# A change to a kernel

A Trainium2 kernel in raw Bass. Each change is traced through the code before it is run; then its result is given, and at the end why.

## The inputs

From the reference program:

~~~python
kernel_name = 'mk_perceiver_d2_seqx_r4_3369b1'
~~~

The reference program's inputs, by name, type and shape:

~~~text
x: float32 [2, 256, 256]
ctx_768: float32 [2, 4096, 192]
L0_xattn_Wq: float32 [256, 1024]
L0_xattn_Wk: float32 [192, 1024]
L0_xattn_Wv: float32 [192, 1024]
L0_xattn_Wo: float32 [1024, 256]
L0_xattn_bo: float32 [256]
L0_xattn_q_down: float32 [256, 32]
L0_xattn_q_up: float32 [32, 1024]
L0_xattn_q_alpha: float32 [1]
L0_xattn_k_down: float32 [192, 32]
L0_xattn_k_up: float32 [32, 1024]
L0_xattn_k_alpha: float32 [1]
L0_xattn_v_down: float32 [192, 32]
L0_xattn_v_up: float32 [32, 1024]
L0_xattn_v_alpha: float32 [1]
L0_xattn_o_down: float32 [1024, 32]
L0_xattn_o_up: float32 [32, 256]
L0_xattn_o_alpha: float32 [1]
L0_xattn_Wk_ipa: float32 [192, 1024]
L0_xattn_Wv_ipa: float32 [192, 1024]
L0_attn_W_in: float32 [1288, 256]
L0_attn_b_in: float32 [1288]
L0_attn_conv_w: float32 [768, 4]
L0_attn_conv_b: float32 [768]
L0_attn_dt_bias: float32 [8]
L0_attn_A_log: float32 [8]
L0_attn_D: float32 [8]
L0_attn_norm_w: float32 [512]
L0_attn_W_out: float32 [256, 512]
L0_attn_b_out: float32 [256]
L0_ffn_gate_w: float32 [8, 256]
L0_ffn_w_gate: float32 [8, 128, 256]
L0_ffn_w_up: float32 [8, 128, 256]
L0_ffn_w_down: float32 [8, 256, 128]
L1_xattn_Wq: float32 [256, 256]
L1_xattn_bq: float32 [256]
L1_xattn_Wk: float32 [192, 256]
L1_xattn_bk: float32 [256]
L1_xattn_Wv: float32 [192, 256]
L1_xattn_bv: float32 [256]
L1_xattn_Wo: float32 [256, 256]
L1_xattn_bo: float32 [256]
L1_xattn_ln_gamma: float32 [256]
L1_xattn_ln_beta: float32 [256]
L1_attn_w_q: float32 [256, 256]
L1_attn_w_k: float32 [256, 256]
L1_attn_w_v: float32 [256, 256]
L1_attn_w_o: float32 [256, 256]
L1_ffn_gate_w: float32 [8, 256]
L1_ffn_beta: float32 [8]
L1_ffn_gate_proj_w: float32 [8, 256, 512]
L1_ffn_up_proj_w: float32 [8, 256, 512]
L1_ffn_down_proj_w: float32 [8, 512, 256]
L1_ffn_shared_gate_w: float32 [1, 256, 512]
L1_ffn_shared_up_w: float32 [1, 256, 512]
L1_ffn_shared_down_w: float32 [1, 512, 256]
~~~

## The kernel

This version passes the check below. Parts that the changes do not touch are left out, as marked.

~~~python
# ... lines 1 to 3 stand in the diff
from concourse import mybir
from concourse.alu_op_type import AluOpType as ALU
F32 = mybir.dt.float32
F32R = mybir.dt.float32r
U32 = mybir.dt.uint32
ACT = mybir.ActivationFunctionType
AX = mybir.AxisListType.X
P = 128
B = 2
L = 256
# ... lines 14 to 19 left out
N = 4096
KT = N // P
LN_EPS = 1e-5
BANK = 512
class Core:
# ... lines 25 to 30 left out
        self.psum = ctx.enter_context(nc.psum_tensor("psum_banks", [P, 8, BANK], F32))
        self.context_parts = nc.dram_tensor("ctx_parts", (B, 3, P, N), F32, kind="Internal").ap()
    def sbuf(self, ctx, name, shape, dtype=F32, side=None):
        return ctx.enter_context(self.nc.sbuf_tensor(self.unused(name), shape, dtype, side=side or "left"))
    def sem(self, ctx, name, lasting=False):
        semaphore = (self.program if lasting else ctx).enter_context(self.nc.semaphore(self.unused(name)))
        if not lasting:
            assert semaphore.num not in self.counted, "a semaphore that hasn't been cleared since its last use"
            self.counted.add(semaphore.num)
        return semaphore
# ... lines 41 to 46 left out
            def _(pool):
                for first, last in zip(firsts, lasts):
                    pool.sem_clear(range(first, last + 1))
        self.counted.clear()
    def unused(self, name):
        self.names[name] = n = self.names.get(name, 0) + 1
        return name if n == 1 else f"{name}_{n}"
def broadcast_rows(ap, n):
    return ap.rearrange("(a n) -> a n", a=1).to_broadcast([n, ap.shape[0]])
# ... lines 56 to 62 left out
            def _(sp):
                sp.dma_start(core.x[:, :, :],
                             core.args["x"].rearrange("b (t p) d -> p (b t) d", p=P)).then_inc(x_in, 16)
                start_large(sp)
                sp.wait_ge(x_in, 16)
            @block.scalar
            def _(act):
                start_small(act)
            @block.gpsimd
            def _(pool):
                pool.memset(core.ident[:, :], 0.0).then_inc(zeroed, 1)
                pool.memset(core.ones[:, :], 1.0)
                pool.wait_ge(zeroed, 1)
                pool.affine_select(out=core.ident[:, :], in_=core.ident[:, :], compare_op=ALU.not_equal, fill=1.0,
                                   base=0, pattern=[[-1, P]], channel_multiplier=1)
def layernorm_transposed(core, xnT, tag, meanwhile=None, rows=None):
    nc, psum = core.nc, core.psum
    with ExitStack() as ctx:
# ... lines 81 to 92 left out
        with nc.Block() as block:
            @block.sync
            def _(sp):
                if meanwhile:
                    meanwhile(sp)
            @block.vector
            def _(dve):
# ... lines 100 to 108 left out
                for t in range(TT):
                    dve.tensor_scalar(xn[:, t, :], core.x[:, t, :], moments[:, t, 0:1], rstd[:, t:t + 1],
                                      ALU.subtract, ALU.mult).then_inc(xn_ready, 1)
# ... lines 112 to 114 left out
            def _(act):
                act.wait_ge(has_moments, TT + 1)
                act.activation(std[:, :], moments[:, :, 1], ACT.Sqrt, bias=eps[:, :]).then_inc(has_std, 1)
                act.wait_ge(transposed, TT)
                act.activation(xnT[:, 0, :], psum[:, 0, :], ACT.Copy)
            @block.tensor
            def _(pe):
                for t in range(TT):
                    pe.wait_ge(xn_ready, t + 1)
                    for c in range(DC):
                        last = pe.transpose(psum[:, c, t * P:(t + 1) * P], xn[:, t, c * P:(c + 1) * P],
                                            core.ident[:, :])
                    last.then_inc(transposed, 1)
# ... lines 128 to 134 left out
CHUNK = 512
CHUNKS = N // CHUNK
STEPS = KT // 2
# ... lines 138 to 169 left out
def l0_weights(core, w_parts, s, wk, wv, parts_stored):
    nc, psum = core.nc, core.psum
    wq, raw, up, down, alpha = s.wq, s.raw, s.up, s.down, s.alpha
    with ExitStack() as ctx:
# ... lines 174 to 183 left out
        with nc.Block() as block:
            @block.sync
            def _(sp):
                for i, w in enumerate((wk, wv)):
                    sp.wait_ge(lo_ready, 2 * i + 2)
                    sp.dma_start(w_parts[i], w[:, :, :].bitcast(F32)).then_inc(parts_stored, 16)
# ... lines 190 to 203 left out
            def _(dve):
                dve.wait_ge(*s.small_in)
                dve.tensor_scalar(alpha_r[:, :], alpha[:, :], 1.0 / RANK, None, ALU.mult).then_inc(alpha_ready, 1)
# ... lines 207 to 211 left out
                for j in range(12):
# ... lines 213 to 217 left out
                    dve.scalar_tensor_tensor(w, psum[:, 2 + j % 4, :], alpha_r[:, j // 4:j // 4 + 1], w,
                                             ALU.mult, ALU.add).then_inc(summed, 1)
            @block.gpsimd
            def _(pool):
                for j, n in enumerate("kv"):
                    out = wk if n == "k" else wv
                    for c in range(2):
                        pool.wait_ge(hi_ready, 2 * j + c + 1)
                        pool.tensor_tensor(out[:, 2 * c + 1, :], raw[n][:, c, :], out[:, 2 * c, :].bitcast(F32),
                                           ALU.subtract).then_inc(lo_ready, 1)
            @block.scalar
            def _(act):
                for j, n in enumerate("kv"):
                    out = wk if n == "k" else wv
                    for c in range(2):
                        act.wait_ge(summed, 4 * j + 2 * c + 2)
                        act.activation(out[:, 2 * c, :], raw[n][:, c, :], ACT.Copy).then_inc(hi_ready, 1)
def l0_queries(core, wq, xnT, qT, last, tokens):
    nc, psum = core.nc, core.psum
# ... lines 237 to 241 left out
            def _(sp):
                for dst, src in last.pairs:
                    sp.dma_start(dst, src).then_inc(last.arrived, 16)
                for step in range(tokens.SLOTS):
                    tokens.start(sp, step)
            @block.tensor
            def _(pe):
                for j in range(PAIRS):
                    if j >= 4:
                        pe.wait_ge(q_kept, j - 3)
                    for c in range(DC):
                        last = pe.matmul(psum[:, j % 4, :], wq[:, c, j * P:(j + 1) * P], xnT[:, c, :],
                                         start=c == 0, stop=c == DC - 1)
                    last.then_inc(q_done, 1)
            @block.vector
            def _(dve):
                for j in range(PAIRS):
                    dve.wait_ge(q_done, j + 1)
                    dve.tensor_copy(qT[:, j, :], psum[:, j % 4, :]).then_inc(q_kept, 1)
# ... lines 261 to 287 left out
def l0_last_weights_and_context(core, last, qT, p_ipaT, parts_stored, first_w, tokens, started, cA_hi, cA_lo, cB):
    nc, psum = core.nc, core.psum
    HK = H0 * IPA
    G, SLOTS, STEPS_C = tokens.G, tokens.SLOTS, tokens.STEPS
    tok, wA, wB = last.tok, last.wA, last.wB
    with ExitStack() as ctx:
# ... lines 294 to 309 left out
        s_done = core.sem(ctx, "s_ipa_done")
# ... lines 311 to 320 left out
            def _(sp):
                sp.wait_ge(parts_stored, 32)
                first_w.load_keys(sp, 0)
                first_w.load_values(sp, 0)
                first_w.load_keys(sp, 1)
                for i in range(started, STEPS_C):
                    if i >= SLOTS:
                        sp.wait_ge(turned, i - SLOTS + 1)
                    tokens.start(sp, i)
            @block.gpsimd
            def _(pool):
                pool.memset(k_block[:, :, :, :], 0.0).then_inc(consts, 1)
# ... lines 333 to 425 left out
            def _(act):
                for i in range(STEPS_C):
                    act.wait_ge(turned, i + 1)
                    act.activation(cA_hi[:, columns_of(i)], psum[:, 2 * (i % 2), :], ACT.Copy).then_inc(hi_ready, 1)
                    act.activation(cB[:, columns_of(i)], psum[:, 2 * (i % 2) + 1, :], ACT.Copy).then_inc(hi_ready, 1)
                    if i == 4:
                        act.wait_ge(soft, 2)
                        act.activation(e[:, :, :], s[:, :, :], ACT.Exp, scale=SCALE0).then_inc(e_ready, 1)
# ... lines 434 to 467 left out
class ContextLoads:
    G = 4
    SLOTS = 4
    STEPS = KT // G
    def __init__(self, core, ctx, b):
        self.core, self.b = core, b
        self.tok = core.sbuf(ctx, f"ctx_tok_b{b}", [P, self.SLOTS, self.G, 2 * P])
        self.arrived = [core.sem(ctx, f"ctx_arrived{i}_b{b}") for i in range(self.SLOTS)]
    def start(self, sp, step):
        rows = slice(step * self.G * P, (step + 1) * self.G * P)
        slot = step % self.SLOTS
# ... lines 479 to 509 left out
    for quad in range(1, UNITS // 2):
# ... lines 511 to 519 left out
def l0_attention(core, keep, late, first_w, cA_hi, cA_lo, cB, qT, p_ipaT):
    nc, psum = core.nc, core.psum
# ... lines 522 to 525 left out
    SLOTS = 4
# ... lines 527 to 536 left out
    with ExitStack() as ctx:
# ... lines 538 to 547 left out
        probs = core.sbuf(ctx, "probs", [P, SLOTS, 2, 2, L])
        sums = core.sbuf(ctx, "sums", [P, 2, 2, L])
        raw = core.sbuf(ctx, "raw_out", [P, 2, L])
        sem = lambda n: core.sem(ctx, n)
# ... lines 552 to 554 left out
        k_done, v_done = sem("k_done"), sem("v_done")
# ... lines 556 to 567 left out
        s_done = sem("scores_done")
        p_ready = sem("probs_ready")
        pv_done = sem("pv_done")
# ... lines 571 to 597 left out
        with nc.Block() as block:
# ... lines 599 to 659 left out
            def _(act):
                def prepare(piece, alone=False):
                    kind, bank = piece[0], bank_of(piece, alone)
# ... lines 663 to 666 left out
                    if kind == "values":
                        _, quad, c = piece
# ... lines 669 to 678 left out
                def weights(n, step):
                    bank = 4 + 2 * (step % 2)
# ... lines 681 to 684 left out
                    scores = psum[:, bank:bank + 2, :].rearrange("p h (k q) -> p h k q", q=L)
                    if step < STEPS - 1:
                        act.activation(probs[:, step % SLOTS, :, :, :], scores, ACT.Exp, scale=SCALE0).then_inc(p_ready, 1)
                    else:
                        act.activation(probs[:, step % SLOTS, :, 0, :], scores[:, :, 0, :], ACT.Exp, scale=SCALE0)
                        act.activation(probs[:, step % SLOTS, :, 1, :], scores[:, :, 1, :], ACT.Exp,
                                       scale=SCALE0, bias=last_bias[:, :]).then_inc(p_ready, 1)
# ... lines 692 to 694 left out
                def shift_banks(step):
                    m, bank = step // STEPS, 4 + 2 * (step % 2)
# ... lines 697 to 736 left out
            def _(dve):
# ... lines 738 to 745 left out
                def prepare(piece, alone=False):
                    kind, bank = piece[0], bank_of(piece, alone)
# ... lines 748 to 869 left out
            def _(pe):
# ... lines 871 to 880 left out
                def prepare(piece, alone=False):
                    kind, bank = piece[0], bank_of(piece, alone)
# ... lines 883 to 896 left out
                    if kind == "values":
                        _, quad, c = piece
# ... lines 899 to 944 left out
                def scores(m, step):
                    bank = 4 + 2 * (step % 2)
# ... lines 947 to 951 left out
                    for k, (part, queries) in enumerate(products):
                        for j in range(2):
                            kt = 2 * step + j
# ... lines 955 to 959 left out
                def weigh(n, step):
# ... lines 961 to 965 left out
                    for j in range(2):
                        kt = 2 * step + j
# ... lines 968 to 1067 left out
def l0_cross_attention(core, keep):
# ... lines 1069 to 1071 left out
    with ExitStack() as attention, ExitStack() as late:
        first_w = FirstWeights(core, attention, w_parts)
        cA_hi = core.sbuf(late, "cA_hi", [P, N], F32R, side="right")
        cA_lo = core.sbuf(late, "cA_lo", [P, N], F32R, side="right")
        cB = core.sbuf(late, "cB", [P, N], F32R, side="right")
# ... lines 1077 to 1100 left out
    nc, psum = core.nc, core.psum
# ... lines 1102 to 1106 left out
            def _(pe):
                for semaphore, count in loads:
                    pe.wait_ge(semaphore, count)
                for i, (src, dst) in enumerate(items):
                    if i >= 8:
                        pe.wait_ge(kept[i % 2], (i - 8) // 2 + 1)
                    rows, cols = src.shape
                    pe.transpose(psum[0:cols, i % 8, 0:rows], src, core.ident[0:rows, 0:rows]).then_inc(turned, 1)
            @block.scalar
            def _(act):
                for i, (src, dst) in enumerate(items):
                    if i % 2 == 0:
                        rows, cols = src.shape
                        act.wait_ge(turned, i + 1)
                        act.activation(dst, psum[0:cols, i % 8, 0:rows], ACT.Copy).then_inc(kept[0], 1)
            @block.vector
            def _(dve):
                for i, (src, dst) in enumerate(items):
                    if i % 2 == 1:
                        rows, cols = src.shape
                        dve.wait_ge(turned, i + 1)
                        dve.tensor_copy(dst, psum[0:cols, i % 8, 0:rows]).then_inc(kept[1], 1)
# ... lines 1129 to 1138 left out
        def _(sp):
            start(sp, 0)
        @block.scalar
        def _(act):
            start(act, 1)
# ... lines 1144 to 1147 left out
        def _(sp):
            for semaphore, count in loads:
                sp.wait_ge(semaphore, count)
# ... lines 1151 to 1153 left out
    nc, psum = core.nc, core.psum
# ... lines 1155 to 1173 left out
            def _(pool):
                pool.memset(xpad[:, :, :, 0:TAPS - 1], 0.0).then_inc(padded, 1)
# ... lines 1176 to 1239 left out
    nc, psum = core.nc, core.psum
# ... lines 1241 to 1324 left out
            def _(act):
                for u in range(UNITS):
                    act.wait_ge(gap_ready, 2 * u + 2)
                    if u >= 2:
                        act.wait_ge(mix_ready, u - 1)
                    act.activation(decay[:, u % 2, :], gap[:, u % 2, :], ACT.Exp).then_inc(decay_ready, 1)
# ... lines 1331 to 1357 left out
    nc, psum = core.nc, core.psum
# ... lines 1359 to 1373 left out
            def _(pool):
                pool.memset(eps[:, :], SSM_EPS).then_inc(biased, 1)
                for c in range(1, XT, 2):
                    pool.tensor_tensor(s.y[:, c, :], s.y[:, c, :], s.z[:, c, :], ALU.mult).then_inc(gated, 1)
                pool.tensor_tensor(core.x[:, :, :], core.x[:, :, :], s.b_out[:, None, :].to_broadcast([P, TT, D]),
                                   ALU.add).then_inc(biased, 1)
# ... lines 1380 to 1486 left out
def route(core, xnT, w, beta, top, weight, tag, sort=None):
    nc, psum = core.nc, core.psum
    with ExitStack() as ctx:
# ... lines 1490 to 1495 left out
        index = core.sbuf(ctx, tag + "_index", [P, TT, 8], U32)
# ... lines 1497 to 1512 left out
            def _(pool):
                pool.iota(number[:, :], pattern=[[1, EX]], base=0, channel_multiplier=0,
                          allow_small_or_imprecise_dtypes=True).then_inc(numbered, 1)
                if sort is not None:
                    sort_constants(pool, sort, numbered)
# ... lines 1518 to 1531 left out
            def _(act):
                act.wait_ge(logit_ready, 1)
                act.activation(e[:, :, :], logit[:, :, :], ACT.Exp, scale=-1.0).then_inc(exp_ready, 1)
# ... lines 1535 to 1601 left out
    nc, psum, a = core.nc, core.psum, core.args
# ... lines 1603 to 1631 left out
                def _(sp):
                    for dst, src in w_l1.pairs:
                        sp.dma_start(dst, src).then_inc(w_l1.arrived, 16)
# ... lines 1635 to 1672 left out
                def _(act):
                    for e in range(EX):
                        act.wait_ge(gate_done, e + 1)
                        if e >= 2:
                            act.wait_ge(hidden_ready, e - 1)
                        act.activation(act_gate[:, e % 2, :], psum[:, 2, :], ACT.Silu).then_inc(silu_ready, 1)
# ... lines 1679 to 1707 left out
RAW_SLOTS = 3
# ... lines 1709 to 1735 left out
    s.before = core.sbuf(ctx, "tokens_before", [P, P])
# ... lines 1737 to 1741 left out
    s.place = core.sbuf(ctx, "choice_place", [P, CHOICES, EX])
    s.own_place = core.sbuf(ctx, "choice_own_place", [P, CHOICES, EX])
    s.slot_f = core.sbuf(ctx, "choice_slot_f", [P, CHOICES])
    s.slot = core.sbuf(ctx, "choice_slot", [P, CHOICES], U32)
# ... lines 1746 to 1760 left out
def l1_mixture(core, s):
    nc, psum, a = core.nc, core.psum, core.args
    with ExitStack() as ctx:
# ... lines 1764 to 1785 left out
        sem = lambda n: core.sem(ctx, "moe1_" + n)
# ... lines 1787 to 1799 left out
        routed, _ = routed_weights(core)
# ... lines 1801 to 1816 left out
        with nc.Block() as block:
            @block.sync
            def _(sp):
                def fetch(i):
                    slot = (i + 1) % RAW_SLOTS
# ... lines 1822 to 1846 left out
            def _(pe):
# ... lines 1848 to 1855 left out
                def product(n, bank, which):
                    hi, lo = x_parts(n)
                    slot = lot(n) % 2
# ... lines 1859 to 1915 left out
            def _(act):
                def split(lot, part):
                    slot, raw = lot % 2, lot % RAW_SLOTS
# ... lines 1919 to 1959 left out
            def _(dve):
                def split(lot, part):
                    slot, raw = lot % 2, lot % RAW_SLOTS
                    dve.wait_ge(w_hi_ready, 3 * lot + part + 1)
                    dve.tensor_tensor(w_lo[:, slot, part, :, :], w_gu[:, raw, part, :, :],
                                      w_hi[:, slot, part, :, :].bitcast(F32), ALU.subtract).then_inc(w_lo_ready, 1)
# ... lines 1966 to 1981 left out
                def find_choices():
                    chosen = sort.sums[:, 0, PAD:, :].rearrange("p (k t) e -> p k t e", k=TOP)
                    dve.tensor_tensor(chosen, sort.index_f[:, :, :].rearrange("p t k -> p k t")[:, :, :, None].to_broadcast([P, TOP, TT, EX]),
                                      sort.number[:, None, None, :].to_broadcast([P, TOP, TT, EX]), ALU.is_equal).then_inc(sorting, 1)
# ... lines 1986 to 1989 left out
                def place_tiles():
                    dve.wait_ge(ranked, 1)
                    ends, counts = sort.ends, psum[:, 7, CHOICES * EX:(CHOICES + 1) * EX]
                    dve.tensor_tensor(sort.over[:, :, :], counts[:, :, None].to_broadcast([P, EX, TT]),
                                      sort.thresholds[:, None, :].to_broadcast([P, EX, TT]), ALU.is_gt).then_inc(sorting, 1)
# ... lines 1995 to 2000 left out
                def place_choices():
# ... lines 2002 to 2004 left out
                    dve.scalar_tensor_tensor(sort.place[:, :, :], starts[:, None, :].to_broadcast([P, CHOICES, EX]), float(P),
                                             ranks, ALU.mult, ALU.add).then_inc(sorting, 1)
                    dve.wait_ge(sorting, 10)
                    dve.tensor_tensor(sort.own_place[:, :, :], sort.place[:, :, :], sort.sums[:, 0, PAD:, :], ALU.mult).then_inc(sorting, 1)
# ... lines 2009 to 2011 left out
                    dve.tensor_copy(sort.slot[:, :], sort.slot_f[:, :]).then_inc(slots_ready, 1)
                def name_experts():
                    dve.tensor_tensor(sort.past[:, :, :], sort.ends[:, 3, None, PAD:].to_broadcast([P, ROUTED, EX]),
                                      sort.tile_number[:, :, None].to_broadcast([P, ROUTED, EX]), ALU.is_le).then_inc(sorting, 1)
# ... lines 2016 to 2019 left out
                def weigh_choices():
                    dve.tensor_tensor(sort.own_weight[:, :, :].rearrange("p (k t) e -> p k t e", k=TOP),
                                      sort.sums[:, 0, PAD:, :].rearrange("p (k t) e -> p k t e", k=TOP),
                                      sort.sigmoid[:, None, :, :].to_broadcast([P, TOP, TT, EX]), ALU.mult).then_inc(sorting, 1)
# ... lines 2024 to 2035 left out
                for n in range(TILES):
# ... lines 2037 to 2044 left out
                    dve.tensor_tensor(hidden[:, n % 2, :], silu[:, n % 2, :], psum[:, 2 + n % 2, :],
                                      ALU.mult).then_inc(hidden_ready, 1)
# ... lines 2047 to 2057 left out
                for t in range(TT):
                    dve.wait_ge(gathered[t], 16 * TOP)
                    for k in range(TOP):
# ... lines 2061 to 2063 left out
                        dve.scalar_tensor_tensor(core.x[:, t, :], picked[:, j, :], sort.weight[:, j:j + 1],
                                                 core.x[:, t, :], ALU.mult, ALU.add).then_inc(x_added, 1)
            @block.gpsimd
            def _(pool):
                def split_down(lot):
                    slot, raw = lot % 2, lot % RAW_SLOTS
# ... lines 2070 to 2081 left out
                for t in range(TT):
                    for k in range(TOP):
                        j = k * TT + t
                        pool.indirect_dma_start(picked[:, j, :], None, s.y_slots[:, :],
                                                bass.IndirectOffsetOnAxis(sort.slot[:, j:j + 1], 0)).then_inc(gathered[t], 16)
H1, HD1 = 16, 16
GROUP = 4
GROUPS = H1 // GROUP
GD = GROUP * HD1
# ... lines 2091 to 2094 left out
def l1x_queries(core, s, first):
    nc, psum = core.nc, core.psum
    with ExitStack() as ctx:
# ... lines 2098 to 2115 left out
        with nc.Block() as block:
            @block.sync
            def _(sp):
                for c in range(C_SLOTS):
                    load_context_parts(sp, core, 0, s.c, c)
                sp.wait_ge(s.arrived, 16 * len(s.pairs))
# ... lines 2122 to 2136 left out
            def _(pool):
                pool.memset(qn[:, :, :, 3, :], 0.0).then_inc(padded, 1)
            @block.vector
            def _(dve):
# ... lines 2141 to 2148 left out
                dve.tensor_scalar(norm[:, :], inv[:, :], SCALE1, None, ALU.mult).then_inc(inv_step, 1)
                dve.wait_ge(inv_step, 3)
                for t in range(TT):
                    dve.tensor_scalar(q_hi[:, t, :, :], s.Qp[:, t, :].rearrange("p (h d) -> p h d", d=HD1),
                                      norm[:, t:t + 1], None, ALU.mult).then_inc(q_hi_ready, 1)
                for t in range(TT):
                    dve.wait_ge(q_hi_ready, t + 1)
                    dve.tensor_copy(qn[:, t, :, 0:2, :],
                                    q_hi[:, t, :, None, :].bitcast(F32).to_broadcast([P, H1, 2, HD1])).then_inc(qn_ready, 1)
                    dve.scalar_tensor_tensor(qn[:, t, :, 2, :], s.Qp[:, t, :].rearrange("p (h d) -> p h d", d=HD1),
                                             norm[:, t:t + 1], q_hi[:, t, :, :].bitcast(F32), ALU.mult,
# ... lines 2160 to 2164 left out
            def _(act):
                for t in range(TT):
                    act.wait_ge(biased, t + 1)
                    act.activation(sq[:, t, :], s.Qp[:, t, :], ACT.Square, accum_out=ss[:, t:t + 1]).then_inc(squared, 1)
                act.wait_ge(squared, TT)
                act.activation(norm[:, :], ss[:, :], ACT.Sqrt).then_inc(norm_ready, 1)
                act.wait_ge(turned, 1)
                for pair in range(1, HEAD_PAIRS, 2):
                    act.activation(s.q_parts[:, pair, :], psum[:, pair, :], ACT.Copy)
def l1x_weights(core, s, first):
    nc = core.nc
    with ExitStack() as ctx:
        raw = first.raw
        hi = core.sem(ctx, "wkv1_hi")
        with nc.Block() as block:
            @block.sync
            def _(sp):
                with nc.allow_non_contiguous_dma(reason="vectors of a few hundred elements as columns"):
                    for dst, src in s.pairs:
                        sp.dma_start(dst, src).then_inc(s.arrived, 16)
            @block.scalar
            def _(act):
                act.wait_ge(first.arrived, 16 * len(first.pairs))
                for c in range(2):
                    act.activation(s.wkv[:, 2 * c, :], raw[:, c, :, :].rearrange("p k n -> p (k n)"),
                                   ACT.Copy).then_inc(hi, 1)
            @block.vector
            def _(dve):
                for c in range(2):
                    dve.wait_ge(hi, c + 1)
                    dve.tensor_tensor(s.wkv[:, 2 * c + 1, :], raw[:, c, :, :].rearrange("p k n -> p (k n)"),
# ... lines 2196 to 2215 stand in the diff
        norm = core.sbuf(ctx, "k1_norm", [P, KT])
        sem = lambda n: core.sem(ctx, n)
        k_done = sem("k1_done")
        k_hi = sem("k1_hi")
        k_lo = sem("k1_lo")
        squared = sem("k1_squared_ready")
        v_done = sem("v1_done")
        v_kept = sem("v1_kept")
        n_done = sem("k1_norms_done")
# ... lines 2225 to 2228 left out
        with nc.Block() as block:
            @block.gpsimd
            def _(pool):
                pool.memset(values[:, :, :, :, HD1], 1.0)
                pool.memset(s.values_flat[:, GROUPS * KT * GROUP * VW:], 0.0)
                if b == 0:
                    for half in range(2):
                        pool.memset(s.k_pairs[:, half, :, :].bitcast(F32), 0.0).then_inc(pairs_padded, 1)
                for c in range(CHUNKS):
                    pool.wait_ge(squared, c * 2 + 4)
# ... lines 2239 to 2246 stand in the diff
                            sp.wait_ge(pairs_padded, 2)
                        sp.wait_ge(k_hi, CHUNKS * 2)
                        sp.wait_ge(k_lo, CHUNKS * 2 + 4)
                        load_key_pairs(sp, s, keys, 0, 0, k_ready)
            @block.tensor
            def _(pe):
                passes = ((0, cA_hi), (1, cA_hi), (0, cA_lo), (2, cB), (3, cB))
                def project_keys(c, slot):
                    pe.wait_ge(arrived[slot], (c // SLOTS + 1) * 48)
                    for d in range(2):
                        pe.wait_ge(k_lo, c * 4 + 2 * d + 2)
                        pe.wait_ge(squared, c * 2 + d + 1)
                        for n, (part, operand) in enumerate(passes):
                            last = pe.matmul(psum[:, 2 + d, :], s.wkv[:, part, d * P:(d + 1) * P], operand[:, slot, :],
                                             start=n == 0, stop=n == len(passes) - 1)
                        last.then_inc(k_done, 1)
                def project_values(c, slot):
                    for half in range(2):
                        pe.wait_ge(v_kept, c * 2 + half + 1)
                        for j in range(2):
                            g = 2 * half + j
                            for n, (part, operand) in enumerate(passes):
                                last = pe.matmul(psum[:, 4 + half, j * D:(j + 1) * D], operand[:, slot, g * P:(g + 1) * P],
                                                 s.wkv[:, part, D:2 * D], start=n == 0, stop=n == len(passes) - 1)
                        last.then_inc(v_done, 1)
# ... lines 2272 to 2279 left out
                for c in range(CHUNKS):
                    project_keys(c, c % SLOTS)
                    if c >= 1:
                        sum_squares(c - 1)
                    project_values(c, c % SLOTS)
                sum_squares(CHUNKS - 1)
            @block.scalar
            def _(act):
                act.sem_inc(squared, 2)
                def keys_hi(c, d):
                    act.wait_ge(k_done, c * 2 + d + 1)
                    for half in range(2):
                        rows = slice(GD * half, GD * (half + 1))
                        act.activation(keys[rows, 2 * d + half, bass.ds(c * CHUNK, CHUNK)], psum[rows, 2 + d, :],
# ... lines 2294 to 2304 left out
                act.activation(norm[:, :], inv_norm[:, :], ACT.Sqrt).then_inc(n_step, 1)
            @block.vector
            def _(dve):
# ... lines 2308 to 2310 left out
                def keys_lo(c, d):
                    for half in range(2):
                        rows, other = slice(GD * half, GD * (half + 1)), slice(GD * (1 - half), GD * (2 - half))
                        dve.wait_ge(k_hi, c * 4 + 2 * d + half + 1)
                        cols = bass.ds(c * CHUNK, CHUNK)
# ... lines 2316 to 2318 left out
                def keep_values(c):
                    for half in range(2):
                        dve.wait_ge(v_done, c * 2 + half + 1)
                        for j in range(2):
                            last = dve.tensor_tensor(
                                values[:, :, bass.ds(c * G + 2 * half + j, 1), :, 0:HD1].rearrange("p g a h d -> p (g a) h d"),
                                psum[:, 4 + half, j * D:(j + 1) * D].rearrange("p (g h d) -> p g h d", h=GROUP, d=HD1),
                                s.bv[:, :].rearrange("p (g h d) -> p g h d", h=GROUP, d=HD1), ALU.add)
                        last.then_inc(v_kept, 1)
                def keep_norms(c):
                    dve.wait_ge(n_done, c + 2)
                    dve.tensor_copy(inv_norm[:, bass.ds(c * G, G)], psum[:, 6 + c % 2, 0:G]).then_inc(n_read, 1)
# ... lines 2331 to 2338 left out
                dve.tensor_scalar(norm[:, :], norm[:, :], NORM_EPS, None, ALU.max).then_inc(n_step, 1)
                dve.wait_ge(n_step, 2)
                dve.reciprocal(inv_norm[:, :], norm[:, :])
HT = KT // 2
PAIR_COPIES = 3 * GROUP
def load_key_pairs(sp, s, keys, g, half, k_ready):
    cols = slice(half * HT * P, (half + 1) * HT * P)
    for r in range(GROUP):
        hi, lo = GD * (g % 2) + HD1 * r, GD * (1 - g % 2) + HD1 * r
        for i, row in enumerate((hi, lo, hi)):
# ... lines 2349 to 2364 stand in the diff
            @block.sync
            def _(sp):
                for n in range(1, HALVES):
                    if n >= 2:
# ... lines 2369 to 2390 stand in the diff
                def scores(step):
                    g, kt = step // KT, step % KT
                    half, at = kt // HT, kt % HT * P
# ... lines 2394 to 2400 stand in the diff
                            last = pe.matmul(psum[:, 2 + 2 * (step % 3) + h, pair * L:(pair + 1) * L],
                                             s.k_pairs[rows, half, pair, at:at + P],
# ... lines 2403 to 2424 stand in the diff
        inv = core.sbuf(ctx, "o1_inv", [P, TT, H1])
        o = core.sbuf(ctx, "o1", [P, TT, D])
        oT = core.sbuf(ctx, "o1T", [P, DC, T])
        y = core.sbuf(ctx, "y1", [P, TT, D])
        stats = core.sbuf(ctx, "y1_stats", [P, TT, 6])
        moments = core.sbuf(ctx, "y1_moments", [P, TT, 2])
        std = core.sbuf(ctx, "y1_std", [P, TT])
        rstd = core.sbuf(ctx, "y1_rstd", [P, TT])
        eps = core.sbuf(ctx, "y1_eps", [P, 1])
        sem = lambda n: core.sem(ctx, n)
        turned, o_step, o_ready, o_turned, oT_ready = (sem(n) for n in ("o1_turned", "o1_inv_ready", "o1_ready", "o1_back", "o1T_ready"))
        y_done, qp_biased, chain, std_ready, x_biased = (sem(n) for n in ("y1_done", "qp_biased", "y1_chain", "y1_std_ready", "x_beta_added"))
        scaled = sem("y1_scaled")
        with nc.Block() as block:
            @block.sync
            def _(sp):
                for dst, src in w_self.pairs:
                    sp.dma_start(dst, src).then_inc(w_self.arrived, 16)
                _, shared = routed_weights(core)
                fetch_expert(w_mixture, sp, 0, shared, 0)
                clear_slots(w_mixture, sp)
            @block.gpsimd
            def _(pool):
                pool.memset(w_mixture.zeros[:, :], 0.0).then_inc(w_mixture.zeros_ready, 1)
                pool.memset(eps[:, :], LN_EPS).then_inc(qp_biased, 1)
                pool.tensor_tensor(s.Qp[:, :, :], s.Qp[:, :, :], s.bo[:, None, :].to_broadcast([P, TT, D]),
                                   ALU.add).then_inc(qp_biased, 1)
                pool.tensor_tensor(core.x[:, :, :], core.x[:, :, :], s.beta[:, None, :].to_broadcast([P, TT, D]),
                                   ALU.add).then_inc(x_biased, 1)
            @block.tensor
            def _(pe):
                for t in range(TT):
                    for g in range(GROUPS):
# ... lines 2458 to 2470 left out
            def _(dve):
                for t in range(TT):
# ... lines 2473 to 2476 left out
                    dve.tensor_tensor(o[:, t, :].rearrange("p (h d) -> p h d", d=HD1), got[:, :, 0:HD1],
                                      inv[:, t, :, None].to_broadcast([P, H1, HD1]), ALU.mult).then_inc(o_ready, 1)
# ... lines 2479 to 2494 left out
                for t in range(TT):
                    dve.tensor_scalar(y[:, t, :], y[:, t, :], moments[:, t, 0:1], rstd[:, t:t + 1], ALU.subtract,
                                      ALU.mult).then_inc(chain, 1)
                for t in range(TT):
                    dve.wait_ge(chain, 3 * TT + 2 + t)
                    dve.tensor_tensor(y[:, t, :], y[:, t, :], s.gamma[:, :], ALU.mult).then_inc(scaled, 1)
                dve.wait_ge(x_biased, 1)
                for t in range(TT):
                    dve.wait_ge(scaled, t + 1)
                    dve.tensor_tensor(core.x[:, t, :], core.x[:, t, :], y[:, t, :], ALU.add)
            @block.scalar
            def _(act):
                act.wait_ge(chain, 3 * TT)
                act.wait_ge(qp_biased, 1)
                act.activation(std[:, :], moments[:, :, 1], ACT.Sqrt, bias=eps[:, :]).then_inc(std_ready, 1)
def l1_cross_attention(core, ctx, first):
# ... lines 2511 to 2520 left out
    s.o_raw = core.sbuf(ctx, "o_raw1", [P, GROUPS, T])
# ... lines 2522 to 2532 left out
    with ExitStack() as big:
        keys = core.sbuf(big, "keys1", [P, GROUPS, N], F32R)
        s.values_flat = core.sbuf(big, "values1", [P, GROUPS * KT * GROUP * VW + 16])
        values = s.values_flat[:, 0:GROUPS * KT * GROUP * VW].rearrange("p (g k h d) -> p g k h d", g=GROUPS, k=KT, h=GROUP)
        inv_norm = core.sbuf(big, "k1_inv_norm", [P, KT])
        s.k_pairs = core.sbuf(big, "k_pairs", [P, 2, 2, N // 2], F32R)
        for b in range(B):
            with ExitStack() as each:
                k_ready = [core.sem(each, f"k_pairs_ready{half}_b{b}") for half in range(2)]
                l1x_keys_values(core, b, s, keys, values, inv_norm, k_ready)
# ... lines 2543 to 2557 left out
def l1_self_attention(core, s):
    nc, psum = core.nc, core.psum
    with ExitStack() as ctx:
# ... lines 2561 to 2575 left out
        with ExitStack() as mid:
# ... lines 2577 to 2579 left out
            parts = core.sbuf(mid, "qk_self_parts", [P, TT, 2, H1, 4, HD1])
            sem = lambda n: core.sem(mid, n)
            qk_done, v_done, rotated, summed, v_kept = (sem(n) for n in ("qk_done", "vself_done", "qk_rotated_step", "qk_summed", "v_self_kept"))
# ... lines 2583 to 2590 left out
            with nc.Block() as block:
                @block.gpsimd
                def _(pool):
                    pool.memset(parts[:, :, 0, :, 3, :], 0.0)
                    pool.memset(parts[:, :, 1, :, 3, 1:HD1], 0.0)
                    pool.memset(parts[:, :, 1, :, 3, 0:1], 1.0).then_inc(padded, 1)
# ... lines 2597 to 2602 left out
                def _(pe):
                    for t in range(TT):
# ... lines 2605 to 2612 left out
                        last.then_inc(v_done, 1)
# ... lines 2614 to 2631 left out
                def _(act):
# ... lines 2633 to 2639 left out
                    for t in range(TT):
                        act.wait_ge(v_done, t + 1)
# ... lines 2642 to 2651 left out
                def _(dve):
                    def rotate(t):
# ... lines 2654 to 2658 left out
                        dve.tensor_tensor(qk[:, t, :].rearrange("p (h d) -> p h d", d=HD1), got,
                                          cos[:, t % 2, None, :].to_broadcast([P, 2 * H1, HD1]), ALU.mult).then_inc(rotated, 1)
                        for part in range(2):
                            dve.tensor_tensor(out[:, :, :, part], pairs[:, :, :, 1 - part],
                                              signed[:, None, :, part].to_broadcast([P, 2 * H1, HD1 // 2]),
                                              ALU.mult).then_inc(rotated, 1)
# ... lines 2665 to 2687 left out
        probs = core.sbuf(ctx, "self_probs", [P, 4, GROUP, L])
# ... lines 2689 to 2694 left out
        sem = lambda n: core.sem(ctx, n)
        s_done, max_ready, neg_ready, p_ready, pv_done, kept, inv_ready, o_ready, back, o_turned, oT_ready, y_done = (
# ... lines 2697 to 2700 left out
        SLOTS = 3
        def bank_of(i):
            return 2 + 2 * (i % SLOTS)
        with nc.Block() as block:
            @block.sync
            def _(sp):
                for b in range(B):
                    tokens = slice(b * L, (b + 1) * L)
                    sp.wait_ge(neg_ready, b + 1)
                    for j in range(HEAD_PAIRS):
                        rows = turned_parts[3 * HD1:3 * HD1 + GD + 1:GD, 0, j, tokens]
                        sp.dma_start(rows.bitcast(F32), neg_turned[2 * j:2 * j + 2, tokens].bitcast(F32)).then_inc(neg_in[b], 16)
            @block.tensor
            def _(pe):
                def scores(i):
                    item, bank = items[i], bank_of(i)
# ... lines 2717 to 2738 left out
                def weigh(item):
# ... lines 2740 to 2774 left out
            def _(act):
                for i, item in enumerate(items):
                    bank = bank_of(i)
# ... lines 2778 to 2789 left out
            def _(dve):
                def keep(item):
                    _, b, g, k = item
                    if k == QT - 1:
                        dve.wait_ge(pv_done, count[item])
                        dve.tensor_copy(o_raw[:, g, b * L:(b + 1) * L], psum[:, (b * GROUPS + g) % 2, 0:L]).then_inc(kept, 1)
                for i, item in enumerate(items):
                    bank = bank_of(i)
# ... lines 2798 to 2826 left out
            def _(sp):
                sp.dma_start(out.rearrange("b (t p) d -> p (b t) d", p=P), core.x[:, :, :]).then_inc(stored, 16)
                sp.wait_ge(stored, 16)
def perceiver(nc, args, out):
    with ExitStack() as ctx:
        core = Core(nc, ctx, args)
# ... lines 2833 to 2866 left out
~~~

## The check

Each version is built for the chip and then run in the instruction-level simulator with its race detector on. The run must end, and the outputs must be finite and agree with the reference within bounds. A version can fail by a data race, a semaphore race, a deadlock, NaN or inf, wrong values, a read of memory that it has not written, or a refusal by the build. The simulator fills memory that was never written with NaN and refuses most reads of bytes that still belong to an earlier tile.

## Change 1, to the kernel above

~~~diff
--- before.py
+++ after.py
@@ -1,3 +1,4 @@
+import math
 from contextlib import ExitStack
 import numpy as np
 import concourse.bass as bass
@@ -2196,20 +2197,22 @@
                                       s.wkv[:, 2 * c, :].bitcast(F32), ALU.subtract)
 C_SLOTS = 3
 C_PARTS_AT = 210912
+C_SLOT_BYTES = 3 * CHUNK * 4
+C_AHEAD = 1
 def context_part_buffers(core, ctx):
     c = Tiles()
-    c.parts = core.nc.alloc_sbuf_tensor_at(core.unused("c1_parts"), [P, 3, C_SLOTS, CHUNK], F32R, offset=C_PARTS_AT)
+    c.parts = core.nc.alloc_sbuf_tensor_at(core.unused("c1_parts"), [P, C_SLOTS, 3, CHUNK], F32R, offset=C_PARTS_AT)
     c.arrived = [[core.sem(ctx, f"c1_arrived{i}_b{b}") for i in range(C_SLOTS)] for b in range(B)]
     return c
 def load_context_parts(sp, core, b, c, n):
     for i in range(3):
-        sp.dma_start(c.parts[:, i, n % C_SLOTS, :].bitcast(F32),
+        sp.dma_start(c.parts[:, n % C_SLOTS, i, :].bitcast(F32),
                      core.context_parts[b, i, :, n * CHUNK:(n + 1) * CHUNK]).then_inc(c.arrived[b][n % C_SLOTS], 16)
 def l1x_keys_values(core, b, s, keys, values, inv_norm, k_ready):
     nc, psum = core.nc, core.psum
     G = 4
     SLOTS = C_SLOTS
-    cA_hi, cA_lo, cB = (s.c.parts[:, i, :, :] for i in range(3))
+    cA_hi, cA_lo, cB = (s.c.parts[:, :, i, :] for i in range(3))
     arrived = s.c.arrived[b]
     with ExitStack() as ctx:
         sq = core.sbuf(ctx, "k1_squared", [P, 2, CHUNK])
@@ -2239,8 +2242,9 @@
                     pool.tensor_tensor(sq[:, 0, :], sq[:, 0, :], sq[:, 1, :], ALU.add).then_inc(sq_summed, 1)
             @block.sync
             def _(sp):
-                for c in range(SLOTS, CHUNKS):
-                    sp.wait_ge(v_done, 2 * (c - SLOTS + 1))
+                for c in range(C_AHEAD if b > 0 else SLOTS, CHUNKS):
+                    if c >= SLOTS:
+                        sp.wait_ge(v_done, 2 * (c - SLOTS + 1))
                     load_context_parts(sp, core, b, s.c, c)
                     if c == CHUNKS // 2 + 2:
                         if b == 0:
@@ -2349,16 +2353,33 @@
             to = GD * (r % 2) + HD1 * i
             sp.dma_start(s.k_pairs[to:to + HD1, half, r // 2, :].bitcast(F32),
                          keys[row:row + HD1, g, cols].bitcast(F32)).then_inc(k_ready[half], 16)
+QUAD = 4
+ORDER_IN_QUAD = (1, 2, 3, 0)
+OTHER = 0
+EULER = math.e
+def weighing_place(step):
+    return step // QUAD * QUAD + ORDER_IN_QUAD.index(step % QUAD)
+def weighed_step(place):
+    return place // QUAD * QUAD + ORDER_IN_QUAD[place % QUAD]
+def steps_of_scalar(step):
+    return step // QUAD * (QUAD - 1) + sum(r != OTHER for r in range(step % QUAD + 1))
 def l1x_attention(core, b, s, keys, inv_norm, k_ready):
     nc, psum = core.nc, core.psum
     HALVES = 2 * GROUPS
     STEPS1 = GROUPS * KT
     with ExitStack() as ctx:
         PROB_SLOTS = 3
+        OTHER_SLOTS = 2
         probs = core.sbuf(ctx, "probs1", [P, PROB_SLOTS, GROUP, L])
+        probs_p = core.nc.alloc_sbuf_tensor_at(core.unused("probs1_by_gpsimd"), [P, OTHER_SLOTS, GROUP, L], F32,
+                                               offset=C_PARTS_AT + C_SLOT_BYTES)
+        euler = core.sbuf(ctx, "euler", [P, 1])
         sem = lambda n: core.sem(ctx, n)
         s_done = sem("scores1_done")
         p_ready = sem("probs1_ready")
+        scaled = sem("scores1_scaled")
+        power_ready = sem("probs1_by_gpsimd_ready")
+        euler_set = sem("euler_set")
         pv_done = sem("pv1_done")
         kept = sem("o1_kept")
         with nc.Block() as block:
@@ -2369,22 +2390,46 @@
                         sp.wait_ge(pv_done, (n - 1) * HT)
                     load_key_pairs(sp, s, keys, n // 2, n % 2, k_ready)
                     if n == 1 and b + 1 < B:
-                        for c in range(C_SLOTS):
+                        for c in range(C_AHEAD):
                             load_context_parts(sp, core, b + 1, s.c, c)
             @block.vector
             def _(dve):
-                for g in range(GROUPS):
+                def scale(quad):
+                    step, slot = quad * QUAD + OTHER, quad % OTHER_SLOTS
+                    kt, bank = step % KT, 2 + 2 * (step % 3)
+                    dve.wait_ge(s_done, step + 1)
+                    if quad >= OTHER_SLOTS:
+                        dve.wait_ge(pv_done, weighing_place(step - OTHER_SLOTS * QUAD) + 1)
+                    dve.tensor_scalar(probs_p[:, slot, :, :], psum[:, bank:bank + 2, :].rearrange("p t (a q) -> p (t a) q", q=L),
+                                      inv_norm[:, kt:kt + 1], None, ALU.mult).then_inc(scaled, 1)
+                def keep(g):
                     dve.wait_ge(pv_done, (g + 1) * KT)
                     dve.tensor_copy(s.o_raw[:, g, b * L:(b + 1) * L], psum[:, g % 2, 0:L]).then_inc(kept, 1)
+                for quad in range(STEPS1 // QUAD):
+                    scale(quad)
+                    if quad % (KT // QUAD) == 0 and quad > 0:
+                        keep(quad // (KT // QUAD) - 1)
+                keep(GROUPS - 1)
+            @block.gpsimd
+            def _(pool):
+                pool.memset(euler[:, :], EULER).then_inc(euler_set, 1)
+                pool.wait_ge(euler_set, 1)
+                for quad in range(STEPS1 // QUAD):
+                    slot = quad % OTHER_SLOTS
+                    pool.wait_ge(scaled, quad + 1)
+                    pool.tensor_tensor(probs_p[:, slot, :, :], euler[:, 0:1, None].to_broadcast([P, GROUP, L]),
+                                       probs_p[:, slot, :, :], ALU.pow).then_inc(power_ready, 1)
             @block.scalar
             def _(act):
                 for step in range(STEPS1):
-                    kt = step % KT
+                    if step % QUAD == OTHER:
+                        continue
+                    kt, slot = step % KT, (steps_of_scalar(step) - 1) % PROB_SLOTS
                     act.wait_ge(s_done, step + 1)
-                    if step >= PROB_SLOTS:
-                        act.wait_ge(pv_done, step - PROB_SLOTS + 1)
+                    if step >= QUAD:
+                        act.wait_ge(pv_done, weighing_place(step - QUAD) + 1)
                     bank = 2 + 2 * (step % 3)
-                    act.activation(probs[:, step % PROB_SLOTS, :, :], psum[:, bank:bank + 2, :].rearrange("p t (a q) -> p (t a) q", q=L),
+                    act.activation(probs[:, slot, :, :], psum[:, bank:bank + 2, :].rearrange("p t (a q) -> p (t a) q", q=L),
                                    ACT.Exp, scale=inv_norm[:, kt:kt + 1]).then_inc(p_ready, 1)
             @block.tensor
             def _(pe):
@@ -2394,7 +2439,10 @@
                     if kt % HT == 0:
                         pe.wait_ge(k_ready[half], (g + 1) * PAIR_COPIES * 16)
                     if step >= 3:
-                        pe.wait_ge(p_ready, step - 2)
+                        if (step - 3) % QUAD == OTHER:
+                            pe.wait_ge(scaled, (step - 3) // QUAD + 1)
+                        else:
+                            pe.wait_ge(p_ready, steps_of_scalar(step - 3))
                     for pair in range(2):
                         for h in range(2):
                             rows = slice(GD * h, GD * (h + 1))
@@ -2403,22 +2451,28 @@
                                              s.q_parts[rows, 2 * g + pair, b * L:(b + 1) * L], start=True, stop=True)
                     last.then_inc(s_done, 1)
                 def weigh(step):
-                    g, kt = step // KT, step % KT
-                    pe.wait_ge(p_ready, step + 1)
-                    if kt == 0 and g >= 2:
+                    g, kt, place = step // KT, step % KT, weighing_place(step) % KT
+                    if step % QUAD == OTHER:
+                        pe.wait_ge(power_ready, step // QUAD + 1)
+                        weights = probs_p[:, step // QUAD % OTHER_SLOTS, :, :]
+                    else:
+                        pe.wait_ge(p_ready, steps_of_scalar(step))
+                        weights = probs[:, (steps_of_scalar(step) - 1) % PROB_SLOTS, :, :]
+                    if place == 0 and g >= 2:
                         pe.wait_ge(kept, g - 1)
                     for r in range(GROUP):
                         at = ((g * KT + kt) * GROUP + r) * VW
                         last = pe.matmul(psum[32 * r:32 * r + 32, g % 2, 0:L], s.values_flat[:, at:at + 32],
-                                         probs[:, step % PROB_SLOTS, r % 2 * 2 + r // 2, :], start=kt == 0, stop=kt == KT - 1,
+                                         weights[:, r % 2 * 2 + r // 2, :], start=place == 0, stop=place == KT - 1,
                                          tile_position=(0, 32 * r))
                     last.then_inc(pv_done, 1)
                 scores(0)
                 scores(1)
-                for step in range(STEPS1):
-                    if step + 2 < STEPS1:
-                        scores(step + 2)
-                    weigh(step)
+                scores(2)
+                for place in range(STEPS1):
+                    if place + 3 < STEPS1:
+                        scores(place + 3)
+                    weigh(weighed_step(place))
 def l1x_output(core, s, w_self, w_mixture):
     nc, psum = core.nc, core.psum
     with ExitStack() as ctx:
~~~

### Trace

1. The diff, in order.
 - `import math`.
 - `C_SLOT_BYTES = 3 * CHUNK * 4`, `C_AHEAD = 1`. `c.parts` changes from [P, 3, C_SLOTS, CHUNK] to [P, C_SLOTS, 3, CHUNK], with the DMA target and the views `cA_hi, cA_lo, cB` re-indexed.
 - The sync loop of `l1x_keys_values` starts at 1 for b = 1 and at 3 for b = 0, with the `v_done` wait only for c >= 3.
 - New index helpers.
 - In `l1x_attention`: `probs_p` over slots 1 and 2 of the context parts, `euler`, and semaphores `scaled`, `power_ready`, `euler_set`.
 - Prefetch for the next batch shrinks to one chunk.
 - Vector scales every fourth score tile, GpSimd raises e to it, and Scalar does the other three.
 - Tensor waits, start/stop flags and issue order change (three scores ahead, weighing order 1, 2, 3, 0).

2. Bytes. `C_SLOT_BYTES` = 6144. `c.parts` covers 210912 to 229344, below 229376. `probs_p` starts at 217056 and takes 2*4*256*4 = 8192, ending at 225248. It lies inside slots 1 and 2 and leaves slot 0 (210912 to 217056) alone. `euler` adds one 4-byte column to the stack; that growth is small, and the total cannot be formed.

3. Re-indexed views. `s.c.parts[:, :, i, :]` then `operand[:, slot, :]` gives parts[:, slot, i, :], the bytes `load_context_parts` writes. The slice `g * P:(g + 1) * P` is inside the 512 elements. The loads in `l1x_queries` go through the same function, so they follow the new layout.

4. Does the reduced prefetch leave a chunk unloaded? b = 0: chunks 0, 1, 2 come from `l1x_queries`, 3 to 7 from the loop. b = 1: chunk 0 comes from the b = 0 attention, 1 to 7 from the loop. For slot 1 the counts are 48 (c = 1), 96 (c = 4), 144 (c = 7), matching `(c // SLOTS + 1) * 48`. Chunk 3 waits `v_done` 2, chunk 4 waits 4. Reaching `v_done` 4 implies Tensor already passed the 48 wait on slot 1, so two fills of one slot never share an unfinished count. The branch at c = 6 still runs.

5. Can the prefetch or the leftover parts touch `probs_p` while it lives? In the b = 0 attention, SP writes only slot 0. Slots 1 and 2 were last filled by chunks 7 and 5, and Tensor waited for both before projecting, in the preceding block. The b = 1 loads into slots 1 and 2 are issued in the next `nc.Block()`, after the weighings that read `probs_p`. Those accesses are separated by the block end. Whether `alloc_sbuf_tensor_at` objects to an overlap with a live tensor is not visible; it is an explicit-offset call, and it remains a risk.

6. Helpers. `weighing_place`: 1→0, 2→1, 3→2, 0→3. `weighed_step` inverts it. `steps_of_scalar`: 1→1, 2→2, 3→3, 5→4, 6→5, 7→6. Scalar skips steps 0, 4, 8, so its nth increment of `p_ready` matches. `OTHER` is 0, equal to `step % 4 == 0`.

7. First trips on Tensor. scores(0), (1), (2) fill banks 2-3, 4-5, 6-7. Place 0: scores(3) rewrites banks 2-3 and waits `scaled` 1, which Vector gives after reading step 0; weigh(1) waits `p_ready` 1. Place 1: scores(4) waits `p_ready` 1, the reader of step 1; weigh(2). Place 2: scores(5) waits 2; weigh(3) waits 3. Place 3: scores(6) waits `steps_of_scalar(3)` = 3; weigh(0) waits `power_ready` 1. Place 4: scores(7) waits `scaled` 2; weigh(5) waits 4. Each bank pair is rewritten only after its own reader, and a later reader needs `s_done` of the rewrite, so Vector and Scalar never share a bank.

8. Probability slots. Step 5 uses slot (4-1)%3 = 0, last held by step 1, and waits `pv_done` 1; step 6 waits 2 for slot 1; step 7 waits 3 for slot 2. Vector's quad 2 (step 8, slot 0) waits `weighing_place(0) + 1` = 4, and that fourth weighing itself waited for `power_ready` 1. Thus the overwrite is after both the GpSimd write and the Tensor reads.

9. Is there a cycle? At place p Tensor has issued p weighings and waits for the reader of step p. Scalar for step p needs `pv_done` p-4; Vector needs (p-8)+3+1 = p-4. Both are already issued. weigh at place p needs at most step p+1, whose scores and earlier weighings precede it.

10. `keep` sits between scalings. Quad 8: scale(8) needs `s_done` 33 and `pv_done` 28; scores(32) is issued at place 29, after 29 weighings. Then keep(0) waits `pv_done` 32. Place 31 needs only scores(34), whose wait is on step 31 from Scalar. scale(9) is needed only at place 36. At place 64, g = 2 waits `kept` 1, already reachable; at 96 it waits `kept` 2 from quad 16. keep(3) follows place 127. No cycle appears.

11. Accumulation flags. The first weighing of group 0 is step 1, place 0, `start`; the last is step 28, place 28+3 = 31, `stop`. KT = 32 is a multiple of 4, so no quad crosses a group. The Trainium skill's PSUM page puts the cleared bits at bank times quadrant; each r writes its own 32 partitions, so the four groups stay apart. `keep` reads bank g%2 while Tensor writes the other.

12. Key pairs. SP for n = 2 waits `pv_done` 16 and overwrites half 0. By place 15 scores through 18 precede the weighing, so steps 0 to 15 are read. scores(32) at place 29 waits for that load, which needs only 16 weighings. Place 45 needs n = 3, waiting on 32.

13. New operands. Vector reads one PSUM tensor and a [P, 1] SBUF scalar, and writes SBUF. GpSimd touches only SBUF: `euler` (memset, then a wait on `euler_set`) and `probs_p` in place, on equal partitions. Values: e to (score times inv_norm) equals the Scalar Exp with that scale; fp32 rounding of e costs about 1e-7 per unit of exponent. Is `ALU.pow` allowed in a GpSimd `tensor_tensor`? The Trainium skill does not say; the operand order, base first and exponent second, is the right one.

14. Weighing. Waits, slots, banks and flags all agree. The riskiest new access is the second life of slots 1 and 2 as `probs_p`, closed within the loop by `dve.wait_ge(pv_done, weighing_place(step - OTHER_SLOTS * QUAD) + 1)` and across batches by the block end with `C_AHEAD = 1`. What remains is builder acceptance of `pow` and of the overlap. The forecast is a pass.

Verdict before the run: it passes the check (chance of passing: 78 in 100).

### Result

The version passed the check. It also gave the right result on a Trainium2 chip.

## Why change 1 passed

A near version failed with a data race:

~~~text
RaceCondition: Single-core race (core 0)
WRITE(c1_parts_15167) without proper synchronization with prior op WRITE(probs1_by_gpsimd) which is Pool instruction #312, but this WRITE is only synchronized with Pool instructions through #310. The current op is SDMA packets on HWDGE queue of SP (qSPDynamicHW) engines 0,1,2,3,4,5,6,7,8,9,10,11,12,13,14,15 (#165 on engine 0).
Prior Instruction I-16270 :  PL TensorTensor wait:S[scores1_scaled]>=1 out=[dt.float32@probs1_by_gpsimd_set:[[2048, 128], [1, 1024]]] in=[dt.float32@euler_set:[[1, 128], [0, 4], [0, 256]], dt.float32@probs1_by_gpsimd_set:[[2048, 128], [1, 1024]]] op=AluOpType.pow  update:S[probs1_by_gpsimd_ready]++1
[cut]
~~~

From that version to this one:

~~~diff
--- before.py
+++ after.py
@@ -2198,12 +2198,14 @@
 C_SLOTS = 3
 C_PARTS_AT = 210912
+C_SLOT_BYTES = 3 * CHUNK * 4
+C_AHEAD = 1
 def context_part_buffers(core, ctx):
     c = Tiles()
-    c.parts = core.nc.alloc_sbuf_tensor_at(core.unused("c1_parts"), [P, 3, C_SLOTS, CHUNK], F32R, offset=C_PARTS_AT)
+    c.parts = core.nc.alloc_sbuf_tensor_at(core.unused("c1_parts"), [P, C_SLOTS, 3, CHUNK], F32R, offset=C_PARTS_AT)
     c.arrived = [[core.sem(ctx, f"c1_arrived{i}_b{b}") for i in range(C_SLOTS)] for b in range(B)]
     return c
 def load_context_parts(sp, core, b, c, n):
     for i in range(3):
-        sp.dma_start(c.parts[:, i, n % C_SLOTS, :].bitcast(F32),
+        sp.dma_start(c.parts[:, n % C_SLOTS, i, :].bitcast(F32),
                      core.context_parts[b, i, :, n * CHUNK:(n + 1) * CHUNK]).then_inc(c.arrived[b][n % C_SLOTS], 16)
 def l1x_keys_values(core, b, s, keys, values, inv_norm, k_ready):
@@ -2211,5 +2213,5 @@
     G = 4
     SLOTS = C_SLOTS
-    cA_hi, cA_lo, cB = (s.c.parts[:, i, :, :] for i in range(3))
+    cA_hi, cA_lo, cB = (s.c.parts[:, :, i, :] for i in range(3))
     arrived = s.c.arrived[b]
     with ExitStack() as ctx:
@@ -2241,6 +2243,7 @@
             @block.sync
             def _(sp):
-                for c in range(SLOTS, CHUNKS):
-                    sp.wait_ge(v_done, 2 * (c - SLOTS + 1))
+                for c in range(C_AHEAD if b > 0 else SLOTS, CHUNKS):
+                    if c >= SLOTS:
+                        sp.wait_ge(v_done, 2 * (c - SLOTS + 1))
                     load_context_parts(sp, core, b, s.c, c)
                     if c == CHUNKS // 2 + 2:
@@ -2369,5 +2372,6 @@
         OTHER_SLOTS = 2
         probs = core.sbuf(ctx, "probs1", [P, PROB_SLOTS, GROUP, L])
-        probs_p = core.sbuf(ctx, "probs1_by_gpsimd", [P, OTHER_SLOTS, GROUP, L])
+        probs_p = core.nc.alloc_sbuf_tensor_at(core.unused("probs1_by_gpsimd"), [P, OTHER_SLOTS, GROUP, L], F32,
+                                               offset=C_PARTS_AT + C_SLOT_BYTES)
         euler = core.sbuf(ctx, "euler", [P, 1])
         sem = lambda n: core.sem(ctx, n)
@@ -2387,5 +2391,5 @@
                     load_key_pairs(sp, s, keys, n // 2, n % 2, k_ready)
                     if n == 1 and b + 1 < B:
-                        for c in range(C_SLOTS):
+                        for c in range(C_AHEAD):
                             load_context_parts(sp, core, b + 1, s.c, c)
             @block.vector
~~~

The easiest place to break is the memory shared by `probs_p` and `c1_parts`. While batch 0 attends, SP prefetches context parts for batch 1, and GpSimd writes `probs_p` in the same block with no wait between them.

In the near version `probs_p` came from `core.sbuf`, and the prefetch was `for c in range(C_SLOTS)`. The message names SP's DMA write of `c1_parts` against the Pool `pow` that writes `probs1_by_gpsimd`, ordered only through Pool instruction #310, not #312. A race between the two writes needs shared bytes, so the stack tensor reached into the fixed range from `C_PARTS_AT`; its address is not printed.

This version makes the sharing explicit and disjoint in time. With the slot outermost, slot 0 is bytes 210912 to 217056. `offset=C_PARTS_AT + C_SLOT_BYTES` puts `probs_p` at 217056 to 225248, in slots 1 and 2. `for c in range(C_AHEAD)` with `C_AHEAD = 1` prefetches slot 0 alone. Chunks 1 and 2 of batch 1 are loaded by the next block through `range(C_AHEAD if b > 0 else SLOTS, CHUNKS)`, after the attention block has ended.

The deciding rule is the checker's, from the message: a DMA write over bytes another engine wrote needs a synchronised order with that write.

The trace in hindsight. The forecast was right. Step 5 decided it, with the byte ranges of step 2: in batch 0's attention SP writes only slot 0, and slots 1 and 2 are refilled in the next block.

Step 10 is false in "Place 31 needs only scores(34)": that place weighs step 28, which also waits `power_ready` 8. The value comes from quad 7, scaled before `keep(0)`, so no cycle follows.

The pass settles the open doubts of steps 5 and 13: the builder accepts the overlapping `alloc_sbuf_tensor_at` and `ALU.pow` on GpSimd, and the values hold; the chip run agrees on the result. Step 2 left the stack total unformed. The order across blocks in step 5 rested on the meaning of a block's end, which no printed line shows.

To carry over. When a new buffer shares a fixed-offset region with a DMA prefetch, work out the byte range of each slot and check which slots the prefetch writes while the buffer is live, and that the slots it leaves out are loaded later, after the last use.
